# Two adaptive-norm layers: random-feature attention, routed experts, state-space scan, channel mix

A Trainium2 kernel in Tile, and a series of changes to it. Each change is traced through the code, then its result is given.

The kernel keeps all 8192 tokens of `x` in SBUF and passes them through `attention`, `experts`, `ssm` and `mix`, with the modulation rows computed from `c0` and `c1`. `experts` picks 256 tokens per expert, gathers them from DRAM, runs the expert matmuls and adds the weighted results back by indirect DMA; during expert 4 `taps` writes the lag weights `kr` and the state weights `gk` to DRAM. `ssm` works in chunks of 128 tokens: a matmul with `C_TURN` reverses each chunk along the partitions, `rt` sums a chunk into a state, a scan carries the state over chunks, and the `tap` and `gt` matmuls add into four `ys` banks per group of 32 channels. Tile derives the semaphores from the accesses to each tile, and the pools' `bufs` set how far loads run ahead.

## The inputs

The reference program's inputs, by name, type and shape:

~~~text
L0_attn_query: float32 [4, 2048, 256]
L0_attn_Wq: float32 [256, 256]
L0_attn_bq: float32 [256]
L0_attn_Wk: float32 [256, 256]
L0_attn_bk: float32 [256]
L0_attn_Wv: float32 [256, 256]
L0_attn_bv: float32 [256]
L0_attn_Wo: float32 [256, 256]
L0_attn_bo: float32 [256]
L0_attn_proj: float32 [16, 64, 16]
L0_ffn_Wr: float32 [48, 256]
L0_ffn_W1: float32 [48, 4, 256, 256]
L0_ffn_b1: float32 [48, 4, 256]
L0_ffn_W2: float32 [48, 4, 256, 64]
L0_ffn_b2: float32 [48, 4, 64]
L0_c: float32 [4, 256]
L0_wmod: float32 [256, 1536]
L1_attn_A_log: float32 [16, 256]
L1_attn_B: float32 [16, 256]
L1_attn_C: float32 [256, 16]
L1_attn_D: float32 [256]
L1_ffn_W_r: float32 [256, 256]
L1_ffn_W_k: float32 [256, 256]
L1_ffn_W_v: float32 [256, 256]
L1_ffn_mu_r: float32 [256]
L1_ffn_mu_k: float32 [256]
L1_c: float32 [4, 256]
L1_wmod: float32 [256, 1536]
~~~

## The kernel

This version passes the check below. Parts that the changes do not touch are left out, as marked.

~~~python
from contextlib import ExitStack
import concourse.bass as bass
import concourse.tile as tile
from concourse import mybir
from concourse.masks import make_identity
from concourse._compat import with_exitstack
F32 = mybir.dt.float32
I32 = mybir.dt.int32
BF16 = mybir.dt.bfloat16
AF = mybir.ActivationFunctionType
ALU = mybir.AluOpType
AX = mybir.AxisListType
PSUM = bass.MemoryType.PSUM
DRAM = bass.MemoryType.DRAM
P = 128
B, N, D = 4, 2048, 256
H, DH, J = 16, 16, 64
NE, CAP, NS, M, KO = 48, 256, 4, 256, 64
T = B * N
NB = 4
NT = 4
KC = D // P
NST = 16
NCH = N // P
CG = 32
EPS_LN = 1e-5
EPS_FEAT = 1e-4
EPS_DEN = 0.01
RATIO = J ** -0.5
C_SEL, C_SLOT, C_EROW, C_IOTA, C_PAIR, C_SHIFT, C_LAG, C_SIGN, C_BACK, C_CARRY, C_TURN, C_END = \
    0, 8, 10, 58, 186, 314, 442, 571, 700, 702, 766, 894
class Net:
    def __init__(self, ctx, tc, a, out):
        self.ctx, self.tc, self.nc, self.a, self.out = ctx, tc, tc.nc, a, out
    def setup(self):
        nc, tc, a = self.nc, self.tc, self.a
        cp = self.cp = self.ctx.enter_context(tc.tile_pool(name="const", bufs=1))
        self.dram = self.ctx.enter_context(tc.tile_pool(name="dram", bufs=1, space=DRAM))
        self.stat = self.ctx.enter_context(tc.tile_pool(name="stat", bufs=2))
        self.x = cp.tile([P, T // P, D], F32, name="x")
        self.xs = []
        xv = a["x"].rearrange("(g t p) c -> g p t c", p=P, t=NT)
        for g in range(B * NB):
            xt = self.x[:, g * NT:(g + 1) * NT, :]
            nc.sync.dma_start(out=xt, in_=xv[g])
            self.xs.append(xt)
        self.cst = cp.tile([P, C_END], F32, name="cst")
        nc.scalar.dma_start(out=self.cst, in_=a["cst"])
        self.ident = cp.tile([P, P], F32, name="ident")
        make_identity(nc, self.ident)
        self.ones = cp.tile([P, P], F32, name="ones")
        nc.vector.memset(self.ones, 1.0)
        self.lneps = cp.tile([P, 1], F32, name="lneps")
        nc.vector.memset(self.lneps, EPS_LN)
        self.modT, self.sc = [], []
        with tc.tile_pool(name="modw", bufs=1) as mw, tc.tile_pool(name="modp", bufs=2, space=PSUM) as mp:
            for l in range(2):
                cT = mw.tile([P, KC, B], F32, name=f"cT{l}")
                nc.scalar.dma_start(out=cT, in_=a[f"c{l}"])
                sg = mw.tile([P, KC, B], F32, name=f"sg{l}")
                nc.scalar.activation(sg, cT, AF.Sigmoid)
                sc = cp.tile([P, KC, B], F32, name=f"sc{l}")
                nc.vector.tensor_mul(sc, cT, sg)
                wm = mw.tile([P, KC, 6 * D], F32, name=f"wm{l}")
                nc.scalar.dma_start(out=wm, in_=a[f"wmod{l}"])
                ps = mp.tile([P, 12, B], F32, name="ps_mod")
                for j in range(12):
                    for kc in range(KC):
                        nc.tensor.matmul(ps[:, j, :], wm[:, kc, j * P:(j + 1) * P], sc[:, kc, :],
                                         start=kc == 0, stop=kc == KC - 1)
                mt = cp.tile([P, 12, B], F32, name=f"modT{l}")
                nc.vector.tensor_copy(mt, ps)
                for j in (2, 8):
                    nc.vector.tensor_scalar(mt[:, j:j + 2, :], ps[:, j:j + 2, :], 1.0, None, ALU.add)
                self.clip(mw, mt[:, 4:6, :], ps[:, 4:6, :], [P, 2, B])
                self.modT.append(mt)
                self.sc.append(sc)
    def clip(self, pool, out, g, shape):
        nc = self.nc
        sign = pool.tile(shape, F32, name="clip_s")
        nc.vector.tensor_scalar(sign, g, 0.0, 2.0, ALU.is_ge, ALU.mult)
        mag = pool.tile(shape, F32, name="clip_m")
        nc.vector.tensor_copy(mag, g)
        nc.vector.scalar_tensor_tensor(mag, mag, -1.0, mag, ALU.mult, ALU.max)
        nc.vector.tensor_scalar(mag, mag, 0.25, None, ALU.max)
        nc.vector.scalar_tensor_tensor(out, sign, 1.0, mag, ALU.subtract, ALU.mult)
    def rows(self, pool, psum, l, idx, kind, name):
        nc = self.nc
        bc = pool.tile([P, B, D], F32, name=name, bufs=1)
        with self.tc.tile_pool(name=f"rows_{name}", bufs=1) as tmp:
            w = tmp.tile([P, KC, D], F32, name="wrow")
            nc.scalar.dma_start(out=w, in_=self.a[f"wmod{l}"][:, :, idx * D:(idx + 1) * D])
            sc = tmp.tile([P, KC, B, P], F32, name="scrow")
            nc.vector.tensor_copy(sc, self.sc[l].unsqueeze(3).to_broadcast([P, KC, B, P]))
            for b in range(B):
                ps = psum.tile([P, 512], F32, name="mm")
                for kc in range(KC):
                    nc.tensor.matmul(ps[:, 0:D], sc[:, kc, b, :], w[:, kc, :],
                                     start=kc == 0, stop=kc == KC - 1)
                if kind == "plus1":
                    nc.vector.tensor_scalar(bc[:, b, :], ps[:, 0:D], 1.0, None, ALU.add)
                elif kind == "clip":
                    self.clip(tmp, bc[:, b, :], ps[:, 0:D], [P, D])
                else:
                    nc.vector.tensor_copy(bc[:, b, :], ps[:, 0:D])
        return bc
    def norm_stats(self, b):
        nc = self.nc
        mv = self.stat.tile([P, NB * NT, 2], F32, name="mv")
        for g in range(NB):
            for i in range(NT):
                st = self.stat.tile([P, 6], F32, name="bnst", bufs=4)
                nc.vector.bn_stats(st, self.xs[b * NB + g][:, i, :])
                nc.vector.bn_aggr(mv[:, g * NT + i, :], st)
        sd = self.stat.tile([P, NB * NT], F32, name="sd")
        nc.scalar.activation(sd, mv[:, :, 1], AF.Sqrt, bias=self.lneps)
        rs = self.stat.tile([P, NB * NT], F32, name="rs")
        nc.vector.reciprocal(rs, sd)
        return mv, rs
    def norm_T(self, pool, psum, b, l, first, dst):
# ... lines 121 to 123 left out
        for g in range(NB):
            hT = dst(g)
            xh = pool.tile([P, NT, D], F32, name="xh", bufs=2)
# ... lines 127 to 130 left out
            for kc in range(KC):
                ps = psum.tile([P, 512], F32, name="mm")
# ... lines 133 to 137 left out
    def attention(self):
        nc, tc, a, ident, ones = self.nc, self.tc, self.a, self.ident, self.ones
        sel = self.cst[:, C_SEL:C_SEL + 8]
        with ExitStack() as own:
            def pool(name, bufs, **k):
                return own.enter_context(tc.tile_pool(name=name, bufs=bufs, **k))
# ... lines 144 to 148 left out
            W = {}
            for n in ("Wq", "Wk", "Wv", "Wo"):
                W[n] = aw.tile([P, KC, D], F32, name=n)
                nc.scalar.dma_start(out=W[n], in_=a[n])
            bqk = aw.tile([P, 2, KC], F32, name="bqk")
            nc.scalar.dma_start(out=bqk[:, 0, :], in_=a["bq"])
            nc.scalar.dma_start(out=bqk[:, 1, :], in_=a["bk"])
            bvo = aw.tile([P, 2, D], F32, name="bvo")
            nc.scalar.dma_start(out=bvo[:, 0, :], in_=a["bv"].partition_broadcast(P))
            nc.scalar.dma_start(out=bvo[:, 1, :], in_=a["bo"].partition_broadcast(P))
            pj = aw.tile([P, KC, 512], F32, name="pj")
            nc.scalar.dma_start(out=pj, in_=a["proj"])
            nc.vector.tensor_scalar(pj, pj, float(DH) ** -0.25, None, ALU.mult)
            epsc = aw.tile([P, P], F32, name="epsc")
            nc.vector.memset(epsc, EPS_FEAT)
            def project(hT, w, which, dst):
                sq = a2.tile([P, KC, 512], F32, name="sq")
                for mo in range(KC):
                    ps = pmm.tile([P, 512], F32, name="mm")
                    for kc in range(KC):
                        nc.tensor.matmul(ps, W[w][:, kc, mo * P:(mo + 1) * P], hT[:, kc, :],
                                         start=kc == 0, stop=kc == KC - 1)
                    bias = bqk[:, which, mo:mo + 1]
                    nc.scalar.activation(sq[:, mo, :], ps, AF.Square, bias=bias)
                    nc.vector.tensor_scalar(dst[:, mo, :], ps, bias, None, ALU.add)
                return sq
            def norms(sq, dst):
                ps = pmm.tile([P, 512], F32, name="mm")
                for i in range(NT):
                    for kc in range(KC):
                        c0 = i * H + kc * 8
                        nc.tensor.matmul(ps[:, c0:c0 + 8], sq[:, kc, i * P:(i + 1) * P], sel, start=True, stop=True)
                nc.vector.tensor_copy(dst, ps[:, 0:NT * H].rearrange("p (t h) -> p t h", h=H))
            def features(xT, i, bias):
                ps = pbig.tile([P, H, J], F32, name="big")
                for kc in range(KC):
                    nc.tensor.matmul(ps[:, kc * 8:(kc + 1) * 8, :], xT[:, kc, i * P:(i + 1) * P], pj[:, kc, :],
                                     start=True, stop=True)
                if callable(bias):
                    bias = bias(ps)
                e = a3.tile([P, H, J], F32, name="e")
                nc.vector.tensor_tensor(e, ps, bias.unsqueeze(2).to_broadcast([P, H, J]), ALU.subtract)
                nc.scalar.activation(e, e, AF.Exp)
                return e
            for b in range(B):
                hTs = []
                def block(g):
                    hTs.append(a2.tile([P, KC, 512], F32, name="hT"))
                    return hTs[-1]
                steps = self.norm_T(a2, pmm, b, 0, 0, block)
                qT = ab.tile([P, KC, N], F32, name="qT")
                qd = a2.tile([P, NB * NT, H], F32, name="qd")
                kT = ab.tile([P, KC, N], F32, name="kT")
                kd = a2.tile([P, NB * NT, H], F32, name="kd")
                va = ab.tile([P, NB * NT, 8, 33], F32, name="va")
                nc.gpsimd.memset(va[:, :, :, 32:33], 1.0)
                mk = a2.tile([P, 8, NB], F32, name="mk")
                for blk in range(NB):
# ... lines 207 to 211 left out
                    for i in range(NT):
                        ps = pmm.tile([P, 512], F32, name="mm")
# ... lines 214 to 219 left out
                    for c in range(0, 8, 2):
                        ps = pbig.tile([P, 2, 512], F32, name="big")
# ... lines 222 to 226 left out
                mk8 = a2.tile([P, 8], F32, name="mk8")
                nc.vector.tensor_reduce(mk8, mk, AX.X, ALU.max)
                ps = pmm.tile([P, 512], F32, name="mm")
                nc.tensor.transpose(ps[0:8, 0:P], mk8, ident)
                st = a2.tile([8, 2], F32, name="st")
                nc.vector.tensor_reduce(st, ps[0:8, 0:P].rearrange("p (i j) -> p i j", j=J), AX.X, ALU.max)
                se = a2.tile([8, 8, 2], F32, name="se")
                nc.vector.tensor_tensor(se, ident[0:8, 0:8].unsqueeze(2).to_broadcast([8, 8, 2]),
                                        st.unsqueeze(1).to_broadcast([8, 8, 2]), ALU.mult)
                ps = pmm.tile([P, 512], F32, name="mm")
                nc.tensor.matmul(ps[:, 0:H], ones[0:8, :], se.rearrange("p c i -> p (c i)"), start=True, stop=True)
                kb = a2.tile([P, NB * NT, H], F32, name="kb")
                nc.vector.tensor_tensor(kb, kd, ps[:, 0:H].unsqueeze(1).to_broadcast([P, NB * NT, H]), ALU.add)
                kvp = pacc.tile([P, 8, 33], F32, name="kvp")
                vsp = pacc.tile([P, 8, 33], F32, name="vsp")
# ... lines 242 to 248 left out
                vs = a2.tile([P, 8, 33], F32, name="vs")
                nc.scalar.copy(vs, vsp)
                kv = a2.tile([P, 8, 34], F32, name="kv")
# ... lines 252 to 258 left out
                ps = pmm.tile([P, 512], F32, name="mm")
                nc.tensor.matmul(ps[:, 0:272], epsc, kv.rearrange("p c d -> p (c d)"), start=True, stop=True)
                cv = a2.tile([P, 8, 34], F32, name="cv")
                nc.scalar.copy(cv, ps[:, 0:272].rearrange("p (c d) -> p c d", d=34))
                for blk in range(NB):
                    xt = self.xs[b * NB + blk]
                    for i in range(NT):
                        t = blk * NT + i
                        def bias(ps):
                            qm = a2.tile([P, H], F32, name="qm")
                            nc.vector.tensor_reduce(qm, ps, AX.X, ALU.max)
                            qb = a2.tile([P, H], F32, name="qb")
                            nc.vector.tensor_add(qb, qm, qd[:, t, :])
                            return qb
                        e = features(qT, t, bias).rearrange("p h j -> p (h j)")
                        pt = pbig.tile([P, 8, P], F32, name="big")
                        for c in range(8):
                            nc.tensor.transpose(pt[:, c, :], e[:, c * P:(c + 1) * P], ident)
                        eT = a2.tile([P, 8, P], F32, name="eT")
                        nc.scalar.copy(eT, pt)
                        ps = pmm.tile([P, 512], F32, name="mm")
                        for c in range(8):
                            nc.tensor.matmul(ps[:, c * 34:(c + 1) * 34], eT[:, c, :], kv[:, c, :], start=True, stop=True)
                        nd = a2.tile([P, 8, 34], F32, name="nd")
                        nc.vector.scalar_tensor_tensor(nd, ps[:, 0:272].rearrange("p (c d) -> p c d", d=34), RATIO,
                                                       cv, ALU.mult, ALU.add)
                        rd = a2.tile([P, 8, 2], F32, name="rd")
                        nc.vector.tensor_scalar(rd, nd[:, :, 32:34], EPS_DEN, None, ALU.max)
                        nc.vector.reciprocal(rd, rd)
                        o = a2.tile([P, 8, 2, DH], F32, name="o")
# ... lines 289 to 291 left out
                        ps = pmm.tile([P, 512], F32, name="mm")
                        for kc in range(KC):
                            nc.tensor.transpose(ps[:, kc * P:(kc + 1) * P], of[:, kc * P:(kc + 1) * P], ident)
                        oT = a2.tile([P, D], F32, name="oT")
                        nc.scalar.copy(oT, ps[:, 0:D])
                        ps = pmm.tile([P, 512], F32, name="mm")
# ... lines 298 to 300 left out
                        y = a2.tile([P, D], F32, name="y")
# ... lines 302 to 304 left out
    def experts(self):
# ... lines 306 to 309 left out
        HN = T // 2
        NBK = T // P
        hd = self.dram.tile([T, D], F32, name="hd")
        acc = self.dram.tile([T, D], F32, name="acc")
        tab = self.dram.tile([NE * NBK, 2 * P], F32, name="tab")
        cend = self.dram.tile([NE, NBK], F32, name="cend")
        with tc.tile_pool(name="ew", bufs=2) as ew, tc.tile_pool(name="ep", bufs=1) as ep:
            blk = ep.tile([P, 2, NE], F32, name="blk")
            ridx = ep.tile([P, 2, NE], I32, name="ridx")
            def weights(e):
                w1 = ew.tile([P, NS, KC, M], F32, name="w1")
                nc.sync.dma_start(out=w1, in_=a["W1"][e])
                w2 = ew.tile([P, NS, KC, KO], F32, name="w2")
                nc.sync.dma_start(out=w2, in_=a["W2"][e])
                b2 = ew.tile([1, D], F32, name="b2")
                nc.sync.dma_start(out=b2, in_=a["b2"][e:e + 1, :])
                return w1, w2, b2
            with tc.tile_pool(name="tk", bufs=1) as tk, tc.tile_pool(name="t2", bufs=2) as t2, \
                    tc.tile_pool(name="tp", bufs=3, space=PSUM) as tp:
                lg = tk.tile([P, HN], F32, name="lg")
                with tc.tile_pool(name="lnw", bufs=1) as lw:
                    cb = self.rows(lw, tp, 0, 4, "plus1", "cb")
                    sb = self.rows(lw, tp, 0, 3, "plain", "sb")
                    wr = lw.tile([P, KC, 64], F32, name="wr")
                    nc.scalar.dma_start(out=wr, in_=a["Wr"])
                    zero = lw.tile([P, NT, D], F32, name="zero")
# ... lines 336 to 338 left out
                    for b in range(B):
                        mv, rs = self.norm_stats(b)
                        for g in range(NB):
                            n = b * NB + g
                            h = lw.tile([P, NT, D], F32, name="h", bufs=2)
# ... lines 344 to 351 left out
                            hT = lw.tile([P, KC, 512], F32, name="hTe", bufs=2)
                            for kc in range(KC):
                                ps = tp.tile([P, 512], F32, name="mm")
                                for i in range(NT):
                                    nc.tensor.transpose(ps[:, i * P:(i + 1) * P], h[:, i, kc * P:(kc + 1) * P], ident)
                                nc.scalar.copy(hT[:, kc, :], ps)
                            r = slice(64 * (n // 8), 64 * (n // 8) + 64)
                            ps = tp.tile([P, 512], F32, name="mm")
                            for kc in range(KC):
                                nc.tensor.matmul(ps[r, :], wr[:, kc, :], hT[:, kc, :], start=kc == 0, stop=kc == KC - 1)
                            nc.scalar.activation(lg[r, (n % 8) * 512:(n % 8 + 1) * 512], ps[r, :], AF.Identity)
                with tc.tile_pool(name="tb", bufs=5) as tb:
                    def big(dt=F32):
                        return tb.tile([P, HN], dt, name="bigrow", tag="bigrow")
                    self.route(tk, t2, tp, big, lg, tab, cend)
                    cB = big()[:, 0:NE * NBK]
                    nc.sync.dma_start(out=cB, in_=cend.rearrange("e k -> (e k)").partition_broadcast(P))
                    for sh in range(2):
                        le = big()[:, 0:NE * NBK]
                        nc.vector.tensor_scalar(le, cB, slot[:, sh:sh + 1], None, ALU.is_le)
                        nc.vector.tensor_reduce(blk[:, sh, :], le.rearrange("p (e k) -> p e k", k=NBK), AX.X, ALU.add)
                        nc.vector.tensor_tensor(ridx[:, sh, :], blk[:, sh, :], cst[:, C_EROW:C_EROW + NE], ALU.add)
            with tc.tile_pool(name="e2", bufs=2) as e2, tc.tile_pool(name="e4", bufs=4) as e4, \
                    tc.tile_pool(name="gx", bufs=1) as gx, \
                    tc.tile_pool(name="pt", bufs=2, space=PSUM) as pt, \
                    tc.tile_pool(name="ph", bufs=3, space=PSUM) as ph, \
                    tc.tile_pool(name="py", bufs=2, space=PSUM) as py:
                b1 = gx.tile([P, NE, NS, KC], F32, name="b1")
                nc.scalar.dma_start(out=b1, in_=a["b1"])
                tok = gx.tile([P, 2, NE], I32, name="tok")
                wt = gx.tile([P, 2, NE], F32, name="wt")
                def find(e):
                    xg = []
                    for sh in range(2):
                        g = e4.tile([P, 2 * P], F32, name="g")
                        nc.gpsimd.indirect_dma_start(
                            out=g, out_offset=None, in_=tab[:, :],
                            in_offset=bass.IndirectOffsetOnAxis(ap=ridx[:, sh, e:e + 1], axis=0))
                        junk = e4.tile([P, P], F32, name="junk")
                        cnt = e4.tile([P, 1], F32, name="cnt")
                        nc.vector.tensor_scalar(junk, g[:, 0:P], slot[:, sh:sh + 1], None, ALU.is_le, ALU.add,
                                                accum_out=cnt)
                        nc.vector.scalar_tensor_tensor(tok[:, sh, e:e + 1], blk[:, sh, e:e + 1], float(P), cnt,
                                                       ALU.mult, ALU.add)
                        junk2 = e4.tile([P, P], F32, name="junk2")
                        nc.vector.scalar_tensor_tensor(junk2, iota, cnt, g[:, P:2 * P], ALU.is_equal, ALU.mult,
                                                       accum_out=wt[:, sh, e:e + 1])
                        x = e4.tile([P, D], F32, name="xg", bufs=6)
                        nc.gpsimd.indirect_dma_start(
                            out=x, out_offset=None, in_=hd[:, :],
                            in_offset=bass.IndirectOffsetOnAxis(ap=tok[:, sh, e:e + 1], axis=0))
                        xg.append(x)
                    return xg
                ahead = [find(0), find(1)]
                for e in range(NE):
                    if e == 4:
                        self.taps()
# ... lines 409 to 412 left out
                    ps = pt.tile([P, KC, CAP], F32, name="xt")
# ... lines 414 to 416 left out
                    xT = e2.tile([P, KC, CAP], F32, name="xT")
                    nc.vector.tensor_copy(xT, ps)
                    hg = e2.tile([P, NS, KC, CAP], F32, name="hg")
                    for s in range(NS):
                        ps = ph.tile([P, KC, CAP], F32, name="h")
# ... lines 422 to 427 left out
                    ps = py.tile([P, 2, D], F32, name="y")
                    for sh in range(2):
                        for s in range(NS):
                            col = slice(s * KO, (s + 1) * KO)
                            nc.tensor.matmul(ps[:, sh, col], ones[0:1, :], b2[:, col], start=True, stop=False)
                            for mo in range(KC):
                                nc.tensor.matmul(ps[:, sh, col], hg[:, s, mo, sh * P:(sh + 1) * P], w2[:, s, mo, :],
                                                 start=False, stop=mo == KC - 1)
                    for sh in range(2):
                        ys = e4.tile([P, D], F32, name="ys")
                        nc.vector.tensor_scalar(ys, ps[:, sh, :], wt[:, sh, e:e + 1], None, ALU.mult)
                        nc.gpsimd.indirect_dma_start(
                            out=acc[:, :], out_offset=bass.IndirectOffsetOnAxis(ap=tok[:, sh, e:e + 1], axis=0),
                            in_=ys, in_offset=None, compute_op=ALU.add)
            with tc.tile_pool(name="er", bufs=3) as er, tc.tile_pool(name="epp", bufs=2, space=PSUM) as epp:
                gb = self.rows(er, epp, 0, 5, "clip", "gb")
                av = acc.rearrange("(g t p) c -> g p t c", p=P, t=NT)
                for n in range(B * NB):
                    r = er.tile([P, NT, D], F32, name="r")
                    nc.sync.dma_start(out=r, in_=av[n])
                    nc.vector.tensor_tensor(r, r, gb[:, n // NB, :].unsqueeze(1).to_broadcast([P, NT, D]), ALU.mult)
                    nc.gpsimd.tensor_add(self.xs[n], self.xs[n], r)
    def route(self, tk, t2, tp, big, lg, tab, cend):
        nc, ident, ones, cst = self.nc, self.ident, self.ones, self.cst
        pair = cst[:, C_PAIR:C_PAIR + P]
        shift = cst[:, C_SHIFT:C_SHIFT + P]
        NBK = T // P
        def cross(mat, col):
            ps = tp.tile([P, 512], F32, name="mm")
            nc.tensor.matmul(ps[:, 0:1], mat, col, start=True, stop=True)
            return ps[:, 0:1]
        def column(name):
            return t2.tile([P, 1], F32, name=name)
        mx = column("mx")
        nc.vector.tensor_reduce(mx, lg, AX.X, ALU.max)
        ps = tp.tile([P, 512], F32, name="mm")
        nc.tensor.transpose(ps[0:1, 0:P], mx, ident)
        mr = tk.tile([1, 2, P], F32, name="mr")
# ... lines 466 to 468 left out
        ps = tp.tile([P, 512], F32, name="mm")
# ... lines 470 to 485 left out
        def largest(v, start):
# ... lines 487 to 490 left out
            junk = tk.tile([P, T // 2], BF16, name="junkrow")
# ... lines 492 to 513 left out
        gt = big()
        nc.vector.tensor_scalar(gt, v, t3, None, ALU.is_gt, ALU.add, accum_out=ngt)
        eq = big()
        nc.vector.tensor_scalar(eq, v, t3, None, ALU.is_equal, ALU.add, accum_out=neq)
        need = column("need")
        nc.vector.tensor_scalar(need, cross(pair, ngt), -1.0, float(CAP), ALU.mult, ALU.add)
        off = column("off")
        nc.vector.tensor_copy(off, cross(shift, neq))
        one = ones[:, 0:1].to_broadcast([P, T // 2])
        rank = big()
        nc.vector.tensor_tensor_scan(rank, one, eq, off, ALU.mult, ALU.add)
        nc.vector.scalar_tensor_tensor(eq, rank, need, eq, ALU.is_le, ALU.mult)
        sel = big()
        nc.vector.scalar_tensor_tensor(sel, gt, 1.0, eq, ALU.mult, ALU.add, accum_out=nsel)
        off = column("off")
        nc.vector.tensor_copy(off, cross(shift, nsel))
        cum = big()
        nc.vector.tensor_tensor_scan(cum, one, sel, off, ALU.mult, ALU.add)
        w = big()
        nc.vector.scalar_tensor_tensor(w, u, 1.0, sel, ALU.mult, ALU.mult, accum_out=den)
# ... lines 534 to 536 left out
        ce = tk.tile([P, NBK // 2], F32, name="ce")
# ... lines 538 to 540 left out
        for h in range(2):
            r = slice(64 * h, 64 * h + NE)
            nc.sync.dma_start(out=cv[h], in_=ce[r, :])
            nc.sync.dma_start(out=tv[h][:, :, 0:P], in_=cum[r, :].rearrange("p (k i) -> p k i", i=P))
            nc.scalar.dma_start(out=tv[h][:, :, P:2 * P], in_=w[r, :].rearrange("p (k i) -> p k i", i=P))
    def taps(self):
        nc, tc, a = self.nc, self.tc, self.a
        self.kr = self.dram.tile([D, 2 * P], F32, name="kr")
        self.gk = self.dram.tile([D, NST, P], F32, name="gk")
        lag = self.cst[:, C_LAG:C_LAG + P + 1]
        sign = self.cst[:, C_SIGN:C_SIGN + P + 1]
        sh = [P, NST, P + 1]
        with tc.tile_pool(name="taps", bufs=1) as tp:
            ssm = tp.tile([P, 3, KC, NST], F32, name="ssm")
            for i, n in enumerate(("A_log", "Bs", "Cs")):
                nc.scalar.dma_start(out=ssm[:, i, :, :], in_=a[n])
            dd = tp.tile([P, KC], F32, name="dd")
            nc.scalar.dma_start(out=dd, in_=a["Dd"])
            cbw = tp.tile([P, KC, NST], F32, name="cbw")
            nc.vector.tensor_mul(cbw, ssm[:, 1, :, :], ssm[:, 2, :, :])
            for c in range(KC):
                e = tp.tile(sh, F32, name="etap")
                nc.vector.tensor_tensor(e, ssm[:, 0, c, :].unsqueeze(2).to_broadcast(sh),
                                        lag.unsqueeze(1).to_broadcast(sh), ALU.mult)
                nc.scalar.activation(e, e, AF.Exp)
                nc.vector.tensor_tensor(e, e, cbw[:, c, :].unsqueeze(2).to_broadcast(sh), ALU.mult)
                nc.vector.tensor_tensor(e, e, sign.unsqueeze(1).to_broadcast(sh), ALU.mult)
                k = tp.tile([P, 2 * P], F32, name="ktap")
                nc.gpsimd.memset(k, 0.0)
                nc.vector.tensor_reduce(k[:, P:2 * P], e[:, :, 0:P].rearrange("p s l -> p l s"), AX.X, ALU.add)
                nc.vector.tensor_tensor(k[:, P:P + 1], k[:, P:P + 1], dd[:, c:c + 1], ALU.add)
                nc.scalar.dma_start(out=self.kr[c * P:(c + 1) * P, :], in_=k)
                nc.scalar.dma_start(out=self.gk[c * P:(c + 1) * P, :, :], in_=e[:, :, 1:P + 1])
    def ssm(self):
        nc, tc, a, cst = self.nc, self.tc, self.a, self.cst
        carry = cst[:, C_CARRY:C_CARRY + T // P]
        with ExitStack() as own:
            def pool(name, bufs, **k):
                return own.enter_context(tc.tile_pool(name=name, bufs=bufs, **k))
            hp, gp = pool("sh", 1), pool("sg", 1)
            h = hp.tile([P, D, B, NCH + 1], F32, name="hch")
            nc.gpsimd.memset(h[:, :, :, 0:1], 0.0)
            pn = pool("pn", 1, space=PSUM)
            ga = self.rows(gp, pn, 1, 2, "clip", "ga1")
            with tc.tile_pool(name="sn", bufs=2) as sn:
                cb = self.rows(sn, pn, 1, 1, "plus1", "cb1")
                sb = self.rows(sn, pn, 1, 0, "plain", "sb1")
                for b in range(B):
                    mv, rs = self.norm_stats(b)
                    nb = self.stat.tile([P, NB * NT], F32, name="nb")
                    nc.vector.scalar_tensor_tensor(nb, mv[:, :, 0], -1.0, rs, ALU.mult, ALU.mult)
                    for g in range(NB):
                        xh = sn.tile([P, NT, D], F32, name="xh")
                        for i in range(NT):
                            t = g * NT + i
                            nc.scalar.activation(xh[:, i, :], self.xs[b * NB + g][:, i, :], AF.Identity,
                                                 bias=nb[:, t:t + 1], scale=rs[:, t:t + 1])
                        for i in range(0, NT, 2):
                            ps = pn.tile([P, 2, D], F32, name="turn")
                            nc.tensor.matmul(ps, cst[:, C_TURN:C_TURN + P], xh[:, i:i + 2, :], start=True, stop=True)
                            k = 1 + g * NT + i
                            hm = sn.tile([P, 2, D], F32, name="hm")
                            nc.vector.tensor_tensor(hm, ps, cb[:, b, :].unsqueeze(1).to_broadcast([P, 2, D]), ALU.mult)
                            nc.vector.tensor_tensor(h[:, :, b, k:k + 2].rearrange("p c t -> p t c"), hm,
                                                    sb[:, b, :].unsqueeze(1).to_broadcast([P, 2, D]), ALU.add)
            tt, s2 = pool("tt", 5), pool("s2", 2)
            py, pst = pool("py", 5, space=PSUM), pool("pst", 1, space=PSUM)
            dk = gp.tile([P, D // 4], F32, name="dk")
            nc.scalar.dma_start(out=dk, in_=a["A_quad"])
            nc.scalar.activation(dk, dk, AF.Exp, scale=float(P))
            NG = CG // 4
            for G in range(D // CG):
                c0 = G * CG
                taps = []
                for q in range(4):
                    t = tt.tile([P, 8, P], F32, name="tap")
                    src = bass.AP(tensor=self.kr.tensor, offset=self.kr.offset + (c0 + q * 8) * 2 * P + 1,
                                  ap=[[1, P], [2 * P, 8], [1, P]])
                    nc.sync.dma_start(out=t, in_=src)
                    taps.append(t)
                gt = s2.tile([P, NG, P], F32, name="gt")
                for j in range(4):
                    nc.sync.dma_start(out=gt[32 * j:32 * j + NST, :, :],
                                      in_=self.gk[c0 + j:c0 + CG:4, :, :].rearrange("g s l -> s g l"))
                rt = s2.tile([P, (CG + 1) * NST], F32, name="rt")
                nc.scalar.dma_start(
                    out=rt, in_=a["A_row"][c0 * NST:(c0 + CG + 1) * NST].partition_broadcast(P))
                nc.scalar.activation(rt, rt, AF.Exp, scale=cst[:, C_BACK:C_BACK + 1])
                nc.vector.tensor_scalar(rt, rt, cst[:, C_BACK + 1:C_BACK + 2], None, ALU.mult)
                ps = pst.tile([P, NG, B, NCH], F32, name="st")
                for g in range(NG):
                    for j in range(4):
                        c = 4 * g + j
                        nc.tensor.matmul(ps[32 * j:32 * (j + 1), g, :, :], rt[:, c * NST:c * NST + 32],
                                         h[:, c0 + c, :, 0:NCH], start=g == 0, stop=g == NG - 1, skip_group_check=True)
                d0 = s2.tile([P, NG, T // P], F32, name="d0")
                nc.vector.tensor_tensor(d0, dk[:, G * NG:(G + 1) * NG].unsqueeze(2).to_broadcast([P, NG, T // P]),
                                        carry.unsqueeze(1).to_broadcast([P, NG, T // P]), ALU.mult)
                st = s2.tile([P, NG, B, NCH], F32, name="stt")
                nc.vector.tensor_tensor_scan(st.rearrange("p g b k -> p (g b k)"), d0.rearrange("p g k -> p (g k)"),
                                             ps.rearrange("p g b k -> p (g b k)"), 0.0, ALU.mult, ALU.add)
                ys = [py.tile([P, NG, B, NCH], F32, name="y") for _ in range(4)]
                for j in range(4):
                    for g in range(NG):
                        c = 4 * g + j
                        nc.tensor.matmul(ys[j][:, g, :, :], taps[c // 8][:, c % 8, :], h[:, c0 + c, :, 1:NCH + 1],
                                         start=g == 0, stop=False, skip_group_check=True)
                for g in range(NG):
                    for j in range(4):
                        r = slice(32 * j, 32 * j + NST)
                        nc.tensor.matmul(ys[j][:, g, :, :], gt[r, g, :], st[r, g, :, :],
                                         start=False, stop=g == NG - 1, skip_group_check=True)
                for j in range(4):
                    yo = s2.tile([P, NG, B, NCH], F32, name="yo")
                    gac = ga[:, :, c0 + j:c0 + CG:4].rearrange("p b g -> p g b")
                    nc.vector.tensor_tensor(yo, ys[j], gac.unsqueeze(3).to_broadcast([P, NG, B, NCH]), ALU.mult)
                    xc = self.x[:, :, c0 + j:c0 + CG:4].rearrange("p k g -> p g k")
                    nc.vector.tensor_tensor(xc, xc, yo.rearrange("p g b k -> p g (b k)"), ALU.add)
    def mix(self):
        nc, tc, a = self.nc, self.tc, self.a
        with ExitStack() as own:
            def pool(name, bufs, **k):
                return own.enter_context(tc.tile_pool(name=name, bufs=bufs, **k))
            lw = pool("lw", 1)
            pm = pool("pm", 4, space=PSUM)
            gb = self.rows(lw, pm, 1, 5, "clip", "gb1")
            lh, l2 = pool("lh", 2), pool("l2", 2)
            W = {}
            for n in ("W_r", "W_k", "W_v"):
                W[n] = lw.tile([P, KC, D], F32, name=n)
                nc.scalar.dma_start(out=W[n], in_=a[n])
            mu = lw.tile([P, 2, KC], F32, name="mu")
            nc.scalar.dma_start(out=mu[:, 0, :], in_=a["mu_r"])
            nc.scalar.dma_start(out=mu[:, 1, :], in_=a["mu_k"])
            for b in range(B):
                hT = lh.tile([P, KC, N + 1], F32, name="hT1")
                nc.gpsimd.memset(hT[:, :, 0:1], 0.0)
                list(self.norm_T(l2, pm, b, 1, 6, lambda g: hT[:, :, 1 + g * 512:1 + (g + 1) * 512]))
                for blk in range(NB):
                    xt = self.xs[b * NB + blk]
                    prev = hT[:, :, blk * 512:(blk + 1) * 512]
                    dl = l2.tile([P, KC, 512], F32, name="dl")
                    nc.gpsimd.tensor_sub(dl, hT[:, :, blk * 512 + 1:(blk + 1) * 512 + 1], prev)
                    xrk = []
                    for w in range(2):
                        xm = l2.tile([P, KC, 512], F32, name=f"xm{w}")
                        for kc in range(KC):
                            nc.vector.scalar_tensor_tensor(xm[:, kc, :], dl[:, kc, :], mu[:, w, kc:kc + 1],
                                                           prev[:, kc, :], ALU.mult, ALU.add)
                        xrk.append(xm)
                    xr, xk = xrk
                    ka = l2.tile([P, KC, 512], F32, name="ka")
                    for mo in range(KC):
                        ps = pm.tile([P, 512], F32, name="mm")
                        for kc in range(KC):
                            nc.tensor.matmul(ps, W["W_k"][:, kc, mo * P:(mo + 1) * P], xk[:, kc, :],
                                             start=kc == 0, stop=kc == KC - 1)
                        nc.scalar.activation(ka[:, mo, :], ps, AF.Relu)
                        nc.gpsimd.tensor_mul(ka[:, mo, :], ka[:, mo, :], ka[:, mo, :])
                    ob = l2.tile([P, NT, D], F32, name="ob")
                    for i in range(NT):
                        ps = pm.tile([P, 512], F32, name="mm")
                        for j, (l, w) in enumerate(((xr, "W_r"), (ka, "W_v"))):
                            for kc in range(KC):
                                nc.tensor.matmul(ps[:, j * D:(j + 1) * D], l[:, kc, i * P:(i + 1) * P], W[w][:, kc, :],
                                                 start=kc == 0, stop=kc == KC - 1)
                        r = l2.tile([P, D], F32, name="r")
                        nc.scalar.activation(r, ps[:, 0:D], AF.Sigmoid)
                        nc.vector.tensor_tensor(ob[:, i, :], ps[:, D:2 * D], r, ALU.mult)
                        nc.gpsimd.tensor_mul(ob[:, i, :], ob[:, i, :], gb[:, b, :])
                        nc.gpsimd.tensor_add(ob[:, i, :], ob[:, i, :], xt[:, i, :])
                    n = b * NB + blk
                    nc.sync.dma_start(out=self.out.rearrange("(g t p) c -> g p t c", p=P, t=NT)[n], in_=ob)
@with_exitstack
def adaln_kernel(ctx: ExitStack, tc: tile.TileContext, a, out):
    net = Net(ctx, tc, a, out)
    net.setup()
    net.attention()
    net.experts()
    net.ssm()
    net.mix()
def _arrays(i):
    import numpy as np
    def f(n):
        return np.asarray(i[n])
    def halves(w, n=P):
        return np.ascontiguousarray(np.moveaxis(w.reshape(KC, n, -1), 1, 0)).reshape((n, KC) + w.shape[1:])
    out = {"x": f("L0_attn_query").reshape(T, D)}
    for n, src in (("Wq", "L0_attn_Wq"), ("Wk", "L0_attn_Wk"), ("Wv", "L0_attn_Wv"), ("Wo", "L0_attn_Wo"),
                   ("W_r", "L1_ffn_W_r"), ("W_k", "L1_ffn_W_k"), ("W_v", "L1_ffn_W_v")):
        out[n] = halves(f(src).T)
    for n in ("bq", "bk"):
        out[n] = halves(f("L0_attn_" + n))
    for n in ("bv", "bo"):
        out[n] = f("L0_attn_" + n)
    proj = f("L0_attn_proj")
    pj = np.zeros((KC, 8, DH, 8, J), proj.dtype)
    for h in range(H):
        pj[h // 8, h % 8, :, h % 8, :] = proj[h].T
    out["proj"] = np.ascontiguousarray(np.moveaxis(pj.reshape(KC, P, 8 * J), 1, 0))
    wr = np.zeros((D, 64), np.float32)
    wr[:, 0:NE] = f("L0_ffn_Wr").T
    out["Wr"] = halves(wr)
    out["W1"] = np.ascontiguousarray(f("L0_ffn_W1").reshape(NE, NS, KC, P, M).transpose(0, 3, 1, 2, 4))
    out["W2"] = np.ascontiguousarray(f("L0_ffn_W2").reshape(NE, NS, KC, P, KO).transpose(0, 3, 1, 2, 4))
    out["b1"] = np.ascontiguousarray(f("L0_ffn_b1").reshape(NE, NS, KC, P).transpose(3, 0, 1, 2))
    out["b2"] = f("L0_ffn_b2").reshape(NE, D)
    for l in range(2):
        out[f"c{l}"] = halves(f(f"L{l}_c").T)
        out[f"wmod{l}"] = halves(f(f"L{l}_wmod"))
    al = f("L1_attn_A_log")
    out["A_log"] = halves(al.T)
    out["A_row"] = np.append(al.T.reshape(-1), np.zeros(NST, al.dtype))
    aq = np.zeros((4, 32, D // 4), al.dtype)
    aq[:, 0:NST, :] = al.reshape(NST, D // 4, 4).transpose(2, 0, 1)
    out["A_quad"] = aq.reshape(P, D // 4)
    out["Bs"] = halves(f("L1_attn_B").T)
    out["Cs"] = halves(f("L1_attn_C"))
    out["Dd"] = halves(f("L1_attn_D"))
    out["mu_r"] = halves(f("L1_ffn_mu_r"))
    out["mu_k"] = halves(f("L1_ffn_mu_k"))
    p = np.arange(P)
    cst = np.zeros((P, C_END), np.float32)
    cst[:, C_SEL:C_SEL + 8] = 0.5 * DH ** -0.5 * (p[:, None] // DH == np.arange(8)[None, :])
    cst[:, C_SLOT:C_SLOT + 2] = p[:, None] + P * np.arange(2)[None, :]
    cst[:, C_EROW:C_EROW + NE] = (T // P) * np.arange(NE)[None, :]
    cst[:, C_IOTA:C_IOTA + P] = p[None, :]
    cst[:, C_PAIR:C_PAIR + P] = p[:, None] % 64 == p[None, :] % 64
    cst[:, C_SHIFT:C_SHIFT + P] = p[:, None] + 64 == p[None, :]
    lag = np.arange(P + 1)
    cst[:, C_LAG:C_LAG + P + 1] = lag[None, :]
    cst[:, C_SIGN:C_SIGN + P + 1] = 1.0 - 2.0 * (lag % 2)[None, :]
    cst[:, C_BACK] = p
    cst[:, C_BACK + 1] = 1.0 - 2.0 * (p % 2)
    cst[:, C_TURN:C_TURN + P] = p[:, None] + p[None, :] == P - 1
    cst[:, C_CARRY:C_CARRY + T // P] = (np.arange(T // P) % NCH > 0)[None, :] * (p % 32 < NST)[:, None]
    out["cst"] = cst
    return {n: np.ascontiguousarray(v) for n, v in out.items()}
def _program(arrays, body=adaln_kernel):
    import concourse.bacc as _bacc
    nc = _bacc.Bacc("TRN2", target_bir_lowering=False, num_devices=1)
    args = {n: nc.dram_tensor(f"in_{n}_dram", v.shape, mybir.dt.from_np(v.dtype), kind="ExternalInput").ap()
            for n, v in arrays.items()}
    out = nc.dram_tensor("out_0_dram", (T, D), F32, kind="ExternalOutput").ap()
    with tile.TileContext(nc) as tc:
        body(tc, args, out)
    return nc
def kernel(**inputs):
    from concourse.bass_utils import run_bass_kernel_spmd as _run
    arrays = _arrays(inputs)
    nc = _program(arrays)
    r = _run(nc, [{f"in_{n}_dram": v for n, v in arrays.items()}], core_ids=[0])
    return r.results[0]["out_0_dram"].reshape(B, N, D)
~~~

## The check

Each version is built for the chip and then run in the instruction-level simulator with its race detector on. The run must end, and the outputs must be finite and agree with the reference within bounds. A version can fail by a data race (a PSUM bank conflict among them), a semaphore race, a deadlock, NaN or inf, wrong values, a read of memory that it has not written, or a refusal by the build. The simulator fills memory that was never written with NaN and refuses most reads of bytes that still belong to an earlier tile. Tile gives a tile its slot at its first write; tiles of one tag take their slots in the order in which the code first writes them, while other ready work may be reordered; a deadlock over slots is found when the kernel is built.

## Change 1, to the kernel above

~~~diff
--- before.py
+++ after.py
@@ -404,8 +404,6 @@
                     return xg
                 ahead = [find(0), find(1)]
                 for e in range(NE):
-                    if e == 4:
-                        self.taps()
                     w1, w2, b2 = weights(e)
                     xg = ahead.pop(0)
                     if e + 2 < NE:
@@ -580,7 +578,7 @@
             hp, gp = pool("sh", 1), pool("sg", 1)
             h = hp.tile([P, D, B, NCH + 1], F32, name="hch")
             nc.gpsimd.memset(h[:, :, :, 0:1], 0.0)
-            pn = pool("pn", 1, space=PSUM)
+            pn = pool("pn", 2, space=PSUM)
             ga = self.rows(gp, pn, 1, 2, "clip", "ga1")
             with tc.tile_pool(name="sn", bufs=2) as sn:
                 cb = self.rows(sn, pn, 1, 1, "plus1", "cb1")
@@ -595,14 +593,10 @@
                             t = g * NT + i
                             nc.scalar.activation(xh[:, i, :], self.xs[b * NB + g][:, i, :], AF.Identity,
                                                  bias=nb[:, t:t + 1], scale=rs[:, t:t + 1])
-                        for i in range(0, NT, 2):
-                            ps = pn.tile([P, 2, D], F32, name="turn")
-                            nc.tensor.matmul(ps, cst[:, C_TURN:C_TURN + P], xh[:, i:i + 2, :], start=True, stop=True)
-                            k = 1 + g * NT + i
-                            hm = sn.tile([P, 2, D], F32, name="hm")
-                            nc.vector.tensor_tensor(hm, ps, cb[:, b, :].unsqueeze(1).to_broadcast([P, 2, D]), ALU.mult)
-                            nc.vector.tensor_tensor(h[:, :, b, k:k + 2].rearrange("p c t -> p t c"), hm,
-                                                    sb[:, b, :].unsqueeze(1).to_broadcast([P, 2, D]), ALU.add)
+                        nc.vector.tensor_tensor(xh, xh, cb[:, b, :].unsqueeze(1).to_broadcast([P, NT, D]), ALU.mult)
+                        nc.vector.tensor_tensor(
+                            h[:, :, b, 1 + g * NT:1 + (g + 1) * NT].rearrange("p c t -> p t c"), xh,
+                            sb[:, b, :].unsqueeze(1).to_broadcast([P, NT, D]), ALU.add)
             tt, s2 = pool("tt", 5), pool("s2", 2)
             py, pst = pool("py", 5, space=PSUM), pool("pst", 1, space=PSUM)
             dk = gp.tile([P, D // 4], F32, name="dk")
@@ -717,6 +711,7 @@
     net.setup()
     net.attention()
     net.experts()
+    net.taps()
     net.ssm()
     net.mix()
 def _arrays(i):
~~~

The change calls `taps` after `experts`, gives `pn` two buffers, and replaces the `C_TURN` matmul in `ssm` with multiply and add directly on `xh`. Two things are to be checked: whether `pn`, `py` and `pst` together fit in the eight PSUM banks, and whether the token order along the partitions of `h` is the one that the `tap` loads and the `C_BACK` powers in `rt` assume.

Only `rows` still takes tiles from `pn`: tag `mm`, 512 fp32, one 2 KiB bank. Two buffers make 2 banks, `py` has 5 and `pst` 1, so all 8 banks are used and none is missing. `net.taps()` stands before `net.ssm()`, so `kr` and `gk` are written before they are read.

`src` starts at column 1 with steps `[1, P]` and `[1, P]`, so partition p, column i of a `tap` tile holds column 1+p+i of `kr`. Lag l lies in column 128+l, so the weight there is lag i+p-127, or zero below lag 0. That equals i minus 127-p: partition p must hold token 127-p. `C_BACK` gives partition p the power p, the distance of token 127-p from the chunk's last token.

Now `h` takes `xh` unreversed, with token p on partition p. From its own chunk, output token 0 receives only token 127, at lag 0, and output 127 weights token 0 by lag 0 instead of 127. The state weights token p by power p instead of 127-p. Wrong values leave `ssm`.

Verdict: it gives wrong values.

Result: the version gave wrong values.

~~~text
output 0 (4, 2048, 256): relative error 8.213e-01 (under 2e-2 is asked for); farthest at (0, 815, 61): -119.728515625 for 0.3713670074939728
~~~

## Change 2, to the kernel above

~~~diff
--- before.py
+++ after.py
@@ -23,6 +23,7 @@
 NST = 16
 NCH = N // P
 CG = 32
+NTAP = 5
 EPS_LN = 1e-5
 EPS_FEAT = 1e-4
 EPS_DEN = 0.01
@@ -603,7 +604,9 @@
                             nc.vector.tensor_tensor(hm, ps, cb[:, b, :].unsqueeze(1).to_broadcast([P, 2, D]), ALU.mult)
                             nc.vector.tensor_tensor(h[:, :, b, k:k + 2].rearrange("p c t -> p t c"), hm,
                                                     sb[:, b, :].unsqueeze(1).to_broadcast([P, 2, D]), ALU.add)
-            tt, s2 = pool("tt", 5), pool("s2", 2)
+            s2 = pool("s2", 2)
+            tap = gp.tile([P, NTAP, 8, P], F32, name="tap")
+            nc.gpsimd.memset(tap[0:64, :, :, 0:64], 0.0)
             py, pst = pool("py", 5, space=PSUM), pool("pst", 1, space=PSUM)
             dk = gp.tile([P, D // 4], F32, name="dk")
             nc.scalar.dma_start(out=dk, in_=a["A_quad"])
@@ -613,10 +616,11 @@
                 c0 = G * CG
                 taps = []
                 for q in range(4):
-                    t = tt.tile([P, 8, P], F32, name="tap")
-                    src = bass.AP(tensor=self.kr.tensor, offset=self.kr.offset + (c0 + q * 8) * 2 * P + 1,
-                                  ap=[[1, P], [2 * P, 8], [1, P]])
-                    nc.sync.dma_start(out=t, in_=src)
+                    t = tap[:, (4 * G + q) % NTAP, :, :]
+                    src = bass.AP(tensor=self.kr.tensor, offset=self.kr.offset + (c0 + q * 8) * 2 * P + 65,
+                                  ap=[[1, 64], [2 * P, 8], [1, P]])
+                    nc.sync.dma_start(out=t[64:P, :, :], in_=src)
+                    nc.scalar.copy(t[0:64, :, 64:P], t[64:P, :, 0:64])
                     taps.append(t)
                 gt = s2.tile([P, NG, P], F32, name="gt")
                 for j in range(4):
@@ -640,16 +644,19 @@
                 nc.vector.tensor_tensor_scan(st.rearrange("p g b k -> p (g b k)"), d0.rearrange("p g k -> p (g k)"),
                                              ps.rearrange("p g b k -> p (g b k)"), 0.0, ALU.mult, ALU.add)
                 ys = [py.tile([P, NG, B, NCH], F32, name="y") for _ in range(4)]
+                halves = slice(0, 64), slice(64, P)
                 for j in range(4):
                     for g in range(NG):
                         c = 4 * g + j
-                        nc.tensor.matmul(ys[j][:, g, :, :], taps[c // 8][:, c % 8, :], h[:, c0 + c, :, 1:NCH + 1],
-                                         start=g == 0, stop=False, skip_group_check=True)
+                        for o in halves:
+                            nc.tensor.matmul(ys[j][o, g, :, :], taps[c // 8][:, c % 8, o], h[:, c0 + c, :, 1:NCH + 1],
+                                             start=g == 0, stop=False, skip_group_check=True)
                 for g in range(NG):
                     for j in range(4):
                         r = slice(32 * j, 32 * j + NST)
-                        nc.tensor.matmul(ys[j][:, g, :, :], gt[r, g, :], st[r, g, :, :],
-                                         start=False, stop=g == NG - 1, skip_group_check=True)
+                        for o in halves:
+                            nc.tensor.matmul(ys[j][o, g, :, :], gt[r, g, o], st[r, g, :, :],
+                                             start=False, stop=g == NG - 1, skip_group_check=True)
                 for j in range(4):
                     yo = s2.tile([P, NG, B, NCH], F32, name="yo")
                     gac = ga[:, :, c0 + j:c0 + CG:4].rearrange("p b g -> p g b")
~~~

The change keeps taps in one five-slot tile `tap`, zeroes one quadrant once, loads half of each slot, copies another quadrant, and splits the `ys` matmuls by output half. Two things are to be checked: whether zeros, load and `nc.scalar.copy` together give each slot the values of the full load, and whether `start` on one half of `ys[j]` leaves the other half's sums intact.

The full load puts column 1+p+i of `kr` at partition p, column i, and `k` is zero below column 128. With p and i under 64 that column is at most 127, so the zeros of `tap[0:64, :, :, 0:64]` are its values. Offset `+ 65` starts partition 64 at column 65, which is 1+64. The copy fills (p, 64+i) from (64+p, i): both are column 65+p+i. No later line writes the zeroed quadrant. Slot 0 is loaded again at 4G+q = 5, and Tile orders that load behind the matmuls of G = 0 by the tile's access history.

`ys[j]` holds 8 × 4 × 16 fp32, one 2 KiB bank. The PSUM page of the Trainium skill says that a starting matmul clears written bits over the bank only in the 32-partition quadrants it writes: 0 and 1 for `slice(0, 64)`, 2 and 3 for `slice(64, P)`. Each half starts once, at g = 0. Later g overwrite cleared columns, and the `gt` matmuls with `start=False` add, so both halves keep their sums.

Verdict: it passes the check.

Result: the version passed the check.

## Change 3, on top of change 2

~~~diff
--- before.py
+++ after.py
@@ -23,7 +23,6 @@
 NST = 16
 NCH = N // P
 CG = 32
-NTAP = 5
 EPS_LN = 1e-5
 EPS_FEAT = 1e-4
 EPS_DEN = 0.01
@@ -604,9 +603,7 @@
                             nc.vector.tensor_tensor(hm, ps, cb[:, b, :].unsqueeze(1).to_broadcast([P, 2, D]), ALU.mult)
                             nc.vector.tensor_tensor(h[:, :, b, k:k + 2].rearrange("p c t -> p t c"), hm,
                                                     sb[:, b, :].unsqueeze(1).to_broadcast([P, 2, D]), ALU.add)
-            s2 = pool("s2", 2)
-            tap = gp.tile([P, NTAP, 8, P], F32, name="tap")
-            nc.gpsimd.memset(tap[0:64, :, :, 0:64], 0.0)
+            tt, s2 = pool("tt", 5), pool("s2", 2)
             py, pst = pool("py", 5, space=PSUM), pool("pst", 1, space=PSUM)
             dk = gp.tile([P, D // 4], F32, name="dk")
             nc.scalar.dma_start(out=dk, in_=a["A_quad"])
@@ -616,7 +613,7 @@
                 c0 = G * CG
                 taps = []
                 for q in range(4):
-                    t = tap[:, (4 * G + q) % NTAP, :, :]
+                    t = tt.tile([P, 8, P], F32, name="tap")
                     src = bass.AP(tensor=self.kr.tensor, offset=self.kr.offset + (c0 + q * 8) * 2 * P + 65,
                                   ap=[[1, 64], [2 * P, 8], [1, P]])
                     nc.sync.dma_start(out=t[64:P, :, :], in_=src)
@@ -644,17 +641,24 @@
                 nc.vector.tensor_tensor_scan(st.rearrange("p g b k -> p (g b k)"), d0.rearrange("p g k -> p (g k)"),
                                              ps.rearrange("p g b k -> p (g b k)"), 0.0, ALU.mult, ALU.add)
                 ys = [py.tile([P, NG, B, NCH], F32, name="y") for _ in range(4)]
-                halves = slice(0, 64), slice(64, P)
-                for j in range(4):
+                def tri(j, g, rows, out):
+                    c = 4 * g + j
+                    nc.tensor.matmul(ys[j][out, g, :, :], taps[c // 8][rows, c % 8, out],
+                                     h[rows, c0 + c, :, 1:NCH + 1], start=(j, out.start) not in begun,
+                                     stop=False, skip_group_check=True)
+                    begun.add((j, out.start))
+                begun = set()
+                late, early = slice(0, 64), slice(64, P)
+                early_o, late_o = slice(0, 64), slice(64, P)
+                for u, v in ((0, 1), (2, 3), (1, 0), (3, 2)):
                     for g in range(NG):
-                        c = 4 * g + j
-                        for o in halves:
-                            nc.tensor.matmul(ys[j][o, g, :, :], taps[c // 8][:, c % 8, o], h[:, c0 + c, :, 1:NCH + 1],
-                                             start=g == 0, stop=False, skip_group_check=True)
+                        tri(u, g, late, late_o)
+                        tri(v, g, early, early_o)
+                        tri(v, g, early, late_o)
                 for g in range(NG):
                     for j in range(4):
                         r = slice(32 * j, 32 * j + NST)
-                        for o in halves:
+                        for o in (early_o, late_o):
                             nc.tensor.matmul(ys[j][o, g, :, :], gt[r, g, o], st[r, g, :, :],
                                              start=False, stop=g == NG - 1, skip_group_check=True)
                 for j in range(4):
~~~

The change returns the taps to rotating `tt` tiles without the memset, and `tri` issues the tap matmuls by row and output half in a new order. Two things are to be checked: whether every part of `taps` that `tri` reads was written by the load or the copy, and whether `begun` sets `start` on exactly the first matmul into each half of each `ys[j]`.

`late` rows 0:64 are read only with `late_o`, columns 64:P, which `nc.scalar.copy` writes. `early` rows 64:P are read with both halves, and the DMA loads both. The unwritten quadrant is never an operand.

`begun` is empty for each G. Pass (0, 1) opens (0, 64), (1, 0) and (1, 64); pass (2, 3) opens (2, 64), (3, 0) and (3, 64); the last two open (0, 0) and (2, 0). That is eight starts, one per half.

What decides is the row tiles. Operands of 64 rows and 64 columns sit in row tile 0 or 64 of the array. In pass (0, 1), `tri(v, g, early, late_o)` writes `ys[1][64:P]` from row tile 64. After the 24 matmuls of pass (2, 3), which go to other banks, `tri(u, g, late, late_o)` with u = 1 writes the same bank and partitions from row tile 0. Only issue order on PE separates them; no wait does. The PSUM page of the Trainium skill forbids two row tiles of one mode to write one bank and quadrant unsynchronised, and 64 columns make it a collision.

Verdict: it fails with a data race.

Result: the version failed with a data race.

~~~text
PsumBankConflict: PSUM bank conflict (core 0): PE WRITE(y_13225) and the earlier PE WRITE(y_13225) both use PSUM bank 6, partitions 64-95, and nothing orders them: the earlier instruction is PE instruction #5455 and engine PE is only synchronized with PE instructions through #5402. PSUM collision: two Tensor Engine matmuls from different row tiles (stationary operands at SBUF partitions 64 and 0, tiling mode 64x64) write the same PSUM bank quadrant (partitions 64-127 and 64-127) without ordering. The PE array runs different row tiles of one tiling mode concurrently; on trn2 this is NRT error 1004 (PSUM_COLLISION) at 4 or more fp32 columns per matmul and silently wrong sums at 1-2 columns. Order the two with a semaphore wait, or put them on different banks. (neuron-cc's scheduler fences such pairs, in a pass concourse does not run; Tile serializes the accesses to each PSUM bank.)
[cut]
~~~

## Change 4, to the kernel above

~~~diff
--- before.py
+++ after.py
@@ -404,8 +404,6 @@
                     return xg
                 ahead = [find(0), find(1)]
                 for e in range(NE):
-                    if e == 4:
-                        self.taps()
                     w1, w2, b2 = weights(e)
                     xg = ahead.pop(0)
                     if e + 2 < NE:
@@ -567,10 +565,10 @@
                 nc.vector.tensor_tensor(e, e, sign.unsqueeze(1).to_broadcast(sh), ALU.mult)
                 k = tp.tile([P, 2 * P], F32, name="ktap")
                 nc.gpsimd.memset(k, 0.0)
-                nc.vector.tensor_reduce(k[:, P:2 * P], e[:, :, 0:P].rearrange("p s l -> p l s"), AX.X, ALU.add)
-                nc.vector.tensor_tensor(k[:, P:P + 1], k[:, P:P + 1], dd[:, c:c + 1], ALU.add)
+                nc.vector.tensor_reduce(k[:, 0:P], e[:, :, 1:P + 1].rearrange("p s l -> p l s"), AX.X, ALU.add)
+                nc.vector.tensor_tensor(k[:, P - 1:P], k[:, P - 1:P], dd[:, c:c + 1], ALU.add)
                 nc.scalar.dma_start(out=self.kr[c * P:(c + 1) * P, :], in_=k)
-                nc.scalar.dma_start(out=self.gk[c * P:(c + 1) * P, :, :], in_=e[:, :, 1:P + 1])
+                nc.scalar.dma_start(out=self.gk[c * P:(c + 1) * P, :, :], in_=e[:, :, 0:P])
     def ssm(self):
         nc, tc, a, cst = self.nc, self.tc, self.a, self.cst
         carry = cst[:, C_CARRY:C_CARRY + T // P]
@@ -717,6 +715,7 @@
     net.setup()
     net.attention()
     net.experts()
+    net.taps()
     net.ssm()
     net.mix()
 def _arrays(i):
~~~

The change calls `taps` after `experts`, and shifts which lags go to which columns of `ktap`, and so `kr`, and of `gk`. Two things are to be checked: whether the columns of `kr` that `src` reads in `ssm` hold the lag, or the zero, that each pair of tokens needs, and whether the powers in `gk` match the point in time at which `st` holds the state.

In `ssm`, `src` puts column 1+p+i of `kr` at partition p, column i, and `C_TURN` puts token 127-p on partition p of `h`. Output token i therefore needs lag i+p-127 there, and zero when i+p is under 127. Now `k[:, 0:P]` takes `e[:, :, 1:P + 1]`, so column m holds lag m+1 and columns 128 to 255 stay zero. For i+p of 127 or more the column is at least 128: every past and present token gets zero. For i+p up to 126 the weight is lag p+i+2, on tokens after i. `dd`, in column 127, meets i+p = 126, which is token i+1.

The scan's `st` for a chunk sums the chunk before it, `h[:, c0 + c, :, 0:NCH]`, with power p on token 127-p, so it is the state just after that chunk's last token. Output i lies i+1 steps later. `e[:, :, 0:P]` gives power i, one step short and with the opposite alternating sign.

Calling `taps` after `experts` still precedes `ssm`. The tap matmuls enter `ys[j]` first, and in chunk 0, where the state is zero, they alone already give wrong values.

Verdict: it gives wrong values.

Result: the version gave wrong values.

~~~text
output 0 (4, 2048, 256): relative error 7.769e-01 (under 2e-2 is asked for); farthest at (1, 1520, 127): -125.03909301757812 for 0.9687128663063049
~~~
